# A change to a kernel

A Trainium2 kernel in raw Bass. Each change is traced through the code before it is run; then its result is given, and at the end why.

## The inputs

From the reference program:

~~~python
kernel_name = 'mk_adj_ffn_d1_adj_r2_f0e5ef'
~~~

The reference program's inputs, by name, type and shape:

~~~text
x: float32 [2048, 128]
adj: int32 [2048, 2048]
L0_gnn_positions: float32 [2048, 3]
L0_gnn_curv_feats: float32 [2048, 6]
L0_gnn_W: float32 [128, 128]
L0_gnn_a_l: float32 [8, 16]
L0_gnn_a_r: float32 [8, 16]
L0_gnn_Wc: float32 [8, 6]
L0_gnn_gate: float32 []
L0_ffn_ln1_w: float32 [128]
L0_ffn_ln2_w: float32 [128]
L0_ffn_wq: float32 [128, 128]
L0_ffn_wk: float32 [64, 128]
L0_ffn_wv: float32 [64, 128]
L0_ffn_wo: float32 [128, 128]
L0_ffn_router_w: float32 [8, 128]
L0_ffn_w1: float32 [8, 341, 128]
L0_ffn_w2: float32 [8, 128, 341]
L0_ffn_w3: float32 [8, 341, 128]
~~~

## The kernel

This version passes the check below. Parts that the changes do not touch are left out, as marked.

~~~python
from contextlib import ExitStack
import numpy as np
import concourse.bass as bass
from concourse import mybir
F32 = mybir.dt.float32
F32R = mybir.dt.float32r
BF16 = mybir.dt.bfloat16
I32 = mybir.dt.int32
ALU = mybir.AluOpType
ACT = mybir.ActivationFunctionType
AX = mybir.AxisListType
P = 128
N = 2048
C = 128
NT = N // P
H, D, CF = 8, 16, 6
GI = P // H
GROUPS = N // GI
GPT = P // GI
FR = GI * CF
ER_ROW, CJ_ROW, PAD_ROW, MASK_ROW = FR, FR + H, FR + H + CF, P - GI
HALF = N // 2
LSLOTS = 4
HW = 32
AVG = 4
AVN = AVG * GI
TBANK = [0, 1, 2, 1]
MASKED = 1e9
SLOPE = 0.2
LN_EPS = 1e-5
RMS_EPS = 1e-6
NH, NKV, HD = 4, 2, 32
NREP = NH // NKV
ROPE_BASE = 10000.0
VW = 64
TC = 512
CUT = 1e30
NE, HID = 8, 341
HK = [(0, 128), (128, 128), (256, HID - 256)]
def constants():
    p = np.arange(P)
    c = {}
    c["ident"] = np.eye(P, dtype=np.float32)
    coef = np.zeros((P, P), np.float32)
    i_of, h_of = p // H, p % H
    for r in range(FR):
        coef[r] = 2.0 * (i_of == r // CF)
    for r in range(H):
        coef[ER_ROW + r] = SLOPE / (1 - SLOPE) * (h_of == r)
    coef[CJ_ROW:PAD_ROW] = -1.0
    for r in range(GI):
        coef[MASK_ROW + r] = MASKED * (i_of == r)
    c["coef"] = coef
    gated = np.zeros((P, 2), np.float32)
    gated[:FR, 0] = 1
    gated[CJ_ROW:PAD_ROW, 0] = 1
    gated[:, 1] = 1 - gated[:, 0]
    c["gated"] = gated
    c["headsel"] = (p[:, None] // D == h_of[None, :]).astype(np.float32)
    c["nodesel"] = ((1 - SLOPE) * (i_of[:, None] == np.arange(GI)[None, :])).astype(np.float32)
    inv = 1.0 / ROPE_BASE ** (np.arange(0, HD, 2, dtype=np.float32) / HD)
    freqs = np.outer(np.arange(N, dtype=np.float32), inv)
    emb = np.concatenate([freqs, freqs], axis=-1)
    sign = np.where(np.arange(HD) < HD // 2, -1.0, 1.0).astype(np.float32)
    c["cosT"] = np.tile(np.cos(emb).T, (NH, 1))
    c["sinT"] = np.tile((np.sin(emb) * sign).T, (NH, 1))
    c["causal_ts"] = np.where(p[None, :] > p[:, None], -CUT, 0.0).astype(np.float32)
    c["causal_st"] = c["causal_ts"].T
    c["descend"] = np.tile(np.arange(NE, 0, -1, dtype=np.float32), (P, 1))
    return c
class Names:
    def __init__(self, nc, ctx):
        self.nc, self.ctx = nc, ctx
    def sb(self, name, shape, dt=F32):
        return self.ctx.enter_context(self.nc.sbuf_tensor(name, shape, dt))
    def ps(self, name, shape, dt=F32):
        return self.ctx.enter_context(self.nc.psum_tensor(name, shape, dt))
    def sem(self, name):
        return self.ctx.enter_context(self.nc.semaphore(name))
def chain(engine, semaphore, start=0):
    count = [start]
    def link(instruction):
        instruction.then_inc(semaphore, 1)
        count[0] += 1
        engine.wait_ge(semaphore, count[0])
    return link
def bc(ap, n):
    return ap.rearrange("p (a o) -> p a o", o=1).to_broadcast([ap.shape[0], ap.shape[1], n])
def graph_setup(nc, d, x_sb, values, er08, cj, ci, el08, feat, wlog, ident):
    with ExitStack() as ctx:
        m = Names(nc, ctx)
# ... lines 92 to 117 left out
        def _(sp):
            sp.dma_start(x_sb[:, :, :], d["x"].rearrange("(t p) c -> p t c", p=P)).then_inc(loaded_x, 16)
            for dst, name in ((ident, "ident"), (wt, "WT"), (arl, "a_rl"), (hsel, "headsel"), (nsel, "nodesel"),
                              (val, "curvw"), (coef, "coef"), (gated, "gated"), (ci, "curv_i")):
                sp.dma_start(dst[:, :], d[name]).then_inc(loaded, 16)
            sp.dma_start(gate[:, :], d["gate"].to_broadcast([P, 1])).then_inc(loaded, 16)
            for i in range(GI):
                sp.dma_start(cj[CF * i:CF * i + CF, :], d["curvT"]).then_inc(loaded, 16)
            sp.wait_ge(zeroed, 1)
            for b in range(2):
                sp.dma_start(feat[CJ_ROW:PAD_ROW, b, :], d["curvT"]).then_inc(spread, 16)
            sp.wait_ge(er_done, 4)
            for b in range(2):
                sp.dma_start(feat[ER_ROW:CJ_ROW, b, :], er08[0:H, :]).then_inc(spread, 16)
            sp.wait_ge(spread, 64)
        @block.gpsimd
        def _(pool):
            pool.memset(feat[96:P, :, :], 0.0).then_inc(zeroed, 1)
        @block.vector
        def _(dve):
            link = chain(dve, link_s)
            dve.memset(eps[:, :], LN_EPS).then_inc(fixed, 1)
            link(dve.memset(values[:, :, :, :], 0.0))
            link(dve.memset(values[:, :, :, D:D + 1], 1.0))
            dve.wait_ge(loaded_x, 16)
            link(dve.tensor_reduce(stat[:, 0, :], x_sb[:, :, :], AX.X, ALU.add))
            link(dve.tensor_scalar(stat[:, 1, :], stat[:, 0, :], 1.0 / C, None, ALU.mult))
            dve.tensor_tensor(xc[:, :, :], x_sb[:, :, :], bc(stat[:, 1, :], C), ALU.subtract).then_inc(centred, 1)
            dve.wait_ge(loaded, 16 * (10 + GI))
            for n in range(2):
                dve.tensor_scalar(ar[:, n, :], hsel[:, :], arl[:, n:n + 1], None, ALU.mult).then_inc(ar_ready, 1)
            link(dve.tensor_scalar(gated[:, 0:1], gated[:, 0:1], gate[:, 0:1], None, ALU.mult))
            link(dve.tensor_tensor(gate[:, :], gated[:, 0:1], gated[:, 1:2], ALU.add))
            link(dve.scalar_tensor_tensor(wlog[:, :], val[:, :], gate[:, 0:1], coef[:, :], ALU.mult, ALU.mult))
            dve.wait_ge(squared, 1)
            dve.tensor_reduce(stat[:, 2, :], sq[:, :, :], AX.X, ALU.add).then_inc(var_ready, 1)
            dve.wait_ge(std_ready, 1)
            link(dve.reciprocal(stat[:, 4, :], stat[:, 3, :]))
            dve.tensor_tensor(sq[:, :, :], xc[:, :, :], bc(stat[:, 4, :], C), ALU.mult).then_inc(xn_ready, 1)
            for q in range(4):
                dve.wait_ge(xt_ps, q + 1)
                dve.tensor_copy(xt[:, 512 * q:512 * q + 512], ps[:, q, :]).then_inc(xt_ready, 1)
            for q in range(4):
                dve.wait_ge(h_ps, q + 1)
                dve.tensor_copy(ht[:, 512 * q:512 * q + 512], ps[:, 4 + q, :]).then_inc(h_ready, 1)
            for q in range(4):
                dve.wait_ge(v_ps, q + 1)
                dve.tensor_copy(values[:, 4 * q:4 * q + 4, :, 0:D],
                                ps[:, q, :].rearrange("p (t h e) -> p t h e", t=4, h=H)).then_inc(v_done, 1)
            dve.wait_ge(e_ps, 8)
            dve.tensor_tensor(sq[:, :, :].rearrange("p t (g i) -> p (t g) i", i=GI),
                              ps[:, 0:4, :].rearrange("p q (g i) -> p (q g) i", i=GI),
                              nsel[:, :].rearrange("p (o i) -> p o i", o=1).to_broadcast([P, GROUPS, GI]),
                              ALU.mult).then_inc(el_mul, 1)
            dve.wait_ge(el_mul, 1)
            dve.tensor_reduce(el08[:, :], sq[:, :, :].rearrange("p t (g i) -> p (t g) i", i=GI), AX.X,
                              ALU.add).then_inc(el_done, 1)
        @block.scalar
        def _(act):
            act.wait_ge(centred, 1)
            act.activation(sq[:, :, :], xc[:, :, :], ACT.Square).then_inc(squared, 1)
            act.wait_ge(var_ready, 1)
            act.wait_ge(fixed, 1)
            act.activation(stat[:, 3, :], stat[:, 2, :], ACT.Sqrt, bias=eps[:, 0:1], scale=1.0 / C).then_inc(std_ready, 1)
            for q in range(4):
                act.wait_ge(e_ps, q + 1)
                act.mul(er08[:, 512 * q:512 * q + 512], ps[:, 4 + q, :], 1 - SLOPE).then_inc(er_done, 1)
        @block.tensor
        def _(pe):
            pe.wait_ge(loaded, 16 * (10 + GI))
            pe.wait_ge(xn_ready, 1)
            for q in range(4):
                for k in range(4):
                    mm = pe.transpose(ps[:, q, P * k:P * k + P], sq[:, 4 * q + k, :], ident[:, :])
                mm.then_inc(xt_ps, 1)
            for q in range(4):
                pe.wait_ge(xt_ready, q + 1)
                pe.matmul(ps[:, 4 + q, :], wt[:, :], xt[:, 512 * q:512 * q + 512], start=True, stop=True).then_inc(h_ps, 1)
            for q in range(4):
                for k in range(4):
                    t = 4 * q + k
                    mm = pe.matmul(ps[:, q, P * k:P * k + P], xt[:, P * t:P * t + P], wt[:, :], start=True, stop=True)
                mm.then_inc(v_ps, 1)
            pe.wait_ge(ar_ready, 2)
            pe.wait_ge(h_ready, 4)
            for q in range(4):
                pe.matmul(ps[:, 4 + q, :], ar[:, 0, :], ht[:, 512 * q:512 * q + 512], start=True, stop=True).then_inc(e_ps, 1)
            pe.wait_ge(v_done, 4)
            for q in range(4):
                pe.matmul(ps[:, q, :], ar[:, 1, :], ht[:, 512 * q:512 * q + 512], start=True, stop=True).then_inc(e_ps, 1)
def graph_attention(nc, d, x_sb, values, er08, cj, ci, el08, feat, wlog, ident):
    AHEAD = 2
    with ExitStack() as ctx:
# ... lines 211 to 216 left out
        mx = m.sb("ga_mx", [P, 4, LSLOTS])
# ... lines 218 to 220 left out
        tps = m.ps("ga_tps", [P, 3, 512])
# ... lines 222 to 245 left out
        def tiles(engine, body):
            body(0, True, False)
            with engine.Fori(1, NT - 1) as t:
                body(t, True, True)
            body(NT - 1, False, True)
        def moved(g, q):
            dst = probs_t[:, g // AVG % 2, 4 * q:4 * q + 4, :, GI * (g % AVG):GI * (g % AVG) + GI]
            src = tps[:, TBANK[q], :].rearrange("p (k i h) -> p k h i", k=4, h=H)
            return dst, src
        @block.sync
        def _(sp):
            adj_rows = d["adj"].rearrange("(t p) j -> t p j", p=P)
            def mask_rows(t, g):
                if not (isinstance(t, int) and t == 0 and g < 2):
                    sp.wait_ge(logit_half, 2 * (t * GPT + g - 1))
                sp.dma_start(feat[MASK_ROW:P, g % 2, :], mask[GI * g:GI * g + GI, :]).then_inc(mask_in[g % 2], 16)
            def tile_of_rows(t):
                sp.wait_ge(mask_ready, t + 1)
                if not (isinstance(t, int) and t == NT - 1):
                    nxt = t + 1 if isinstance(t, int) else sp.snap(t + 1)
                    sp.dma_start(adj[:, :], adj_rows[bass.ds(nxt, 1)].rearrange("o p j -> (o p) j")).then_inc(adj_in, 16)
                for g in range(GPT):
                    mask_rows(t, g)
            sp.dma_start(adj[:, :], adj_rows[0]).then_inc(adj_in, 16)
            tile_of_rows(0)
            with sp.Fori(1, NT - 1) as t:
                tile_of_rows(t)
            tile_of_rows(NT - 1)
        @block.vector
        def _(dve):
# ... lines 276 to 281 left out
            def features(t, g):
# ... lines 283 to 286 left out
                dve.tensor_scalar(feat[0:FR, g % 2, :], cj[:, :], ci[0:FR, bass.ds(col, 1)], 0.0,
                                  ALU.subtract, ALU.max).then_inc(feat_ready, 1)
            def add_half(t, g, half):
                s = g % LSLOTS
# ... lines 291 to 297 left out
                dve.tensor_tensor_reduce(part, lps[:, 2 * half:2 * half + 2, :].rearrange("p q n -> p (q n)"), part, 1.0,
                                         -3e38 if half == 0 else mx[:, 0, s:s + 1], ALU.add, ALU.max,
                                         mx[:, half, s:s + 1]).then_inc(max_half, 1)
            def shift(t, g):
                s = g % LSLOTS
                dve.wait_ge(max_half, 2 * (t * GPT + g) + 2)
                dve.tensor_scalar(mx[:, 2, s:s + 1], mx[:, 1, s:s + 1], -0.5 * MASKED, None, ALU.is_gt).then_inc(keep_ready, 1)
                dve.wait_ge(keep_ready, t * GPT + g + 1)
                dve.scalar_tensor_tensor(mx[:, 3, s:s + 1], mx[:, 1, s:s + 1], -1.0, mx[:, 2, s:s + 1],
# ... lines 307 to 324 left out
            for g in range(AHEAD):
# ... lines 326 to 328 left out
                if g == 0:
                    features(0, 2)
            def body(t, ahead, earlier):
                for g in range(GPT):
                    if g == AVG + 1 and earlier:
# ... lines 334 to 350 left out
        def _(act):
            def relu_part(t, g):
                if not (isinstance(t, int) and t == 0 and g < LSLOTS):
                    act.wait_ge(turned, 4 * (t * GPT + g - LSLOTS + 1))
                act.activation(logits[:, g % LSLOTS, :], er08[:, :], ACT.Relu,
                               bias=el08[:, bass.ds(t * GPT + g, 1)]).then_inc(relu_ready, 1)
            def exponent(t, g):
                s = g % LSLOTS
                act.wait_ge(shift_ready, t * GPT + g + 1)
                act.activation(logits[:, s, :], logits[:, s, :], ACT.Exp, bias=mx[:, 3, s:s + 1],
                               scale=mx[:, 2, s:s + 1]).then_inc(probs_ready, 1)
            def move(t, g, q):
                act.wait_ge(turned, 4 * (t * GPT + g) + q + 1)
                if not (isinstance(t, int) and t == 0) and g % AVG == 0:
                    act.wait_ge(av_ready, 2 * t + g // AVG - 1)
                act.copy(*moved(g, q)).then_inc(act_moved, 1)
            def move_av(t, b):
                act.wait_ge(av_ready, 2 * t + b + 1)
                if b == 0 and not (isinstance(t, int) and t == 0):
                    act.wait_ge(out_turned, t)
                act.copy(av_sb[:, :, AVN * b:AVN * b + AVN], av_view).then_inc(av_moved, 1)
            for g in range(AHEAD + 1):
                relu_part(0, g)
            exponent(0, 0)
            def body(t, ahead, earlier):
                for g in range(GPT):
                    if g == AVG and earlier:
                        move_av(t - 1, 1)
                    u, v = divmod(g + 1, GPT)
                    if u == 0 or ahead:
                        exponent(t + u, v)
                    move(t, g, 0)
                    u, v = divmod(g + AHEAD + 1, GPT)
                    if u == 0 or ahead:
                        relu_part(t + u, v)
                    move(t, g, 2)
                    if g == GPT - 1:
                        move_av(t, 0)
            tiles(act, body)
            move_av(NT - 1, 1)
        @block.tensor
        def _(pe):
# ... lines 393 to 434 left out
            def turn_out(t):
                pe.wait_ge(act_moved, 2 * (GPT * t + GPT + AVG + 1) if not (isinstance(t, int) and t == NT - 1) else 2 * GROUPS)
                pe.wait_ge(av_moved, 2 * t + 2)
                for q in range(2):
                    mm = pe.transpose(tps[:, 2, P * q:P * q + P], av_sb[:, q, :], ident[:, :])
                mm.then_inc(out_turned, 1)
            for g in range(AHEAD):
                product(0, g, 0)
                product(0, g, 1)
            def body(t, ahead, earlier):
                for g in range(GPT):
                    u, v = divmod(g + AHEAD, GPT)
# ... lines 447 to 464 left out
            turn_out(NT - 1)
def block_input(nc, d, x_sb, y, ident, qs, ks, vx):
    with ExitStack() as ctx:
        m = Names(nc, ctx)
# ... lines 469 to 472 left out
        ln1 = m.sb("bi_ln1", [P, 1])
        wq = m.sb("bi_wq", [P, 2, NH * HD])
        wk = m.sb("bi_wk", [P, 2, NKV * HD])
        wv = m.sb("bi_wv", [P, NKV * HD])
        cos = m.sb("bi_cos", [P, N])
        sin = m.sb("bi_sin", [P, N])
        rot = m.sb("bi_rot", [P, 2, 2, TC])
        q_hi = m.sb("bi_q_hi", [P, N], F32R)
        q_lo = m.sb("bi_q_lo", [P, N], F32R)
        k_hi = m.sb("bi_k_hi", [NKV * HD, N], F32R)
        k_lo = m.sb("bi_k_lo", [NKV * HD, N], F32R)
        qf = m.sb("bi_qf", [P, N])
        kf = m.sb("bi_kf", [NKV * HD, N])
        ps = m.ps("bi_ps", [P, 8, 512])
        loaded, tables = m.sem("bi_loaded"), m.sem("bi_tables")
# ... lines 488 to 496 left out
        def _(sp):
            sp.dma_start(ln1[:, :], d["ln1"]).then_inc(loaded, 16)
            for k in range(2):
                sp.dma_start(wq[:, k, :], d["wqT"][k]).then_inc(loaded, 16)
                sp.dma_start(wk[:, k, :], d["wkT"][k]).then_inc(loaded, 16)
            sp.dma_start(wv[:, :], d["wvT"]).then_inc(loaded, 16)
            sp.dma_start(cos[:, :], d["cosT"]).then_inc(tables, 16)
            sp.dma_start(sin[:, :], d["sinT"]).then_inc(tables, 16)
            sp.wait_ge(split, 2)
            for g in range(NKV):
                rows = slice(HD * g, HD * g + HD)
                for part, src in enumerate((k_hi, k_hi, k_lo)):
                    sp.dma_start(ks[HD * part:HD * part + HD, g, :].bitcast(F32), src[rows, :].bitcast(F32)).then_inc(stacked, 16)
            sp.wait_ge(split, 4)
            for h in range(NH):
                rows = slice(HD * h, HD * h + HD)
                for part, src in enumerate((q_hi, q_lo, q_hi)):
                    sp.dma_start(qs[HD * part:HD * part + HD, h, :].bitcast(F32), src[rows, :].bitcast(F32)).then_inc(stacked, 16)
            sp.wait_ge(stacked, 16 * 3 * (NKV + NH))
        @block.gpsimd
        def _(pool):
            pool.memset(ks[3 * HD:3 * HD + 1, :, :].bitcast(F32), 1.0).then_inc(fixed, 1)
            pool.wait_ge(fixed, 1)
            pool.memset(vx[:, :, :, :], 0.0).then_inc(fixed, 1)
            pool.wait_ge(fixed, 2)
            pool.memset(vx[:, :, :, HD:HD + 1], 1.0).then_inc(fixed, 1)
        @block.vector
        def _(dve):
            link = chain(dve, link_s)
            link(dve.memset(eps[:, 0:1], LN_EPS))
            link(dve.memset(eps[:, 1:2], RMS_EPS))
            link(dve.tensor_reduce(stat[:, 0, :], x_sb[:, :, :], AX.X, ALU.add))
            link(dve.tensor_scalar(stat[:, 1, :], stat[:, 0, :], 1.0 / C, None, ALU.mult))
            dve.tensor_tensor(y[:, :, :], x_sb[:, :, :], bc(stat[:, 1, :], C), ALU.subtract).then_inc(centred, 1)
            dve.wait_ge(squared, 1)
            dve.tensor_reduce(stat[:, 2, :], sq[:, :, :], AX.X, ALU.add).then_inc(sum_ready, 1)
            dve.wait_ge(std_ready, 1)
            link(dve.reciprocal(stat[:, 4, :], stat[:, 3, :]))
            dve.tensor_tensor(y[:, :, :], y[:, :, :], bc(stat[:, 4, :], C), ALU.mult).then_inc(y_ready, 1)
            dve.wait_ge(squared, 2)
            dve.tensor_reduce(stat[:, 5, :], sq[:, :, :], AX.X, ALU.add).then_inc(sum_ready, 1)
            dve.wait_ge(std_ready, 2)
            link(dve.reciprocal(stat[:, 7, :], stat[:, 6, :]))
            dve.tensor_tensor(sq[:, :, :], y[:, :, :], bc(stat[:, 7, :], C), ALU.mult).then_inc(h_ready, 1)
            dve.wait_ge(loaded, 96)
            for q in range(4):
                dve.wait_ge(ht_ps, q + 1)
                dve.tensor_scalar(ht[:, 512 * q:512 * q + 512], ps[:, q, :], ln1[:, 0:1], None, ALU.mult).then_inc(ht_ready, 1)
            dve.wait_ge(tables, 32)
            for q in range(4):
                cols = slice(512 * q, 512 * q + 512)
                for n, (rows, dst) in enumerate(((NKV * HD, kf), (NH * HD, qf))):
                    bank = 4 * ((q + 1) % 2) + 2 * n
                    u = 2 * q + n
                    dve.wait_ge(qk_ps, u + 1)
                    dve.tensor_tensor(rot[0:rows, n, 0, :], ps[0:rows, bank, :], cos[0:rows, cols], ALU.mult).then_inc(rotated, 1)
                    dve.tensor_tensor(rot[0:rows, n, 1, :], ps[0:rows, bank + 1, :], sin[0:rows, cols], ALU.mult).then_inc(qk_used, 1)
                    dve.wait_ge(rotated, u + 1)
                    dve.wait_ge(qk_used, u + 1)
                    dve.tensor_tensor(dst[:, cols], rot[0:rows, n, 0, :], rot[0:rows, n, 1, :], ALU.add).then_inc(q_done, 1)
                    dve.wait_ge(q_done, u + 1)
            for src, hi, lo in ((kf, k_hi, k_lo), (qf, q_hi, q_lo)):
                last = dve.tensor_copy(hi[:, :], src[:, :]).then_inc(split, 1)
                dve.wait_ge(split, 1 if src is kf else 3)
                dve.tensor_tensor(lo[:, :], src[:, :], hi[:, :].bitcast(F32), ALU.subtract).then_inc(split, 1)
        @block.scalar
        def _(act):
            act.wait_ge(centred, 1)
            act.activation(sq[:, :, :], y[:, :, :], ACT.Square).then_inc(squared, 1)
            act.wait_ge(sum_ready, 1)
            act.activation(stat[:, 3, :], stat[:, 2, :], ACT.Sqrt, bias=eps[:, 0:1], scale=1.0 / C).then_inc(std_ready, 1)
            act.wait_ge(y_ready, 1)
            act.activation(sq[:, :, :], y[:, :, :], ACT.Square).then_inc(squared, 1)
            act.wait_ge(sum_ready, 2)
            act.activation(stat[:, 6, :], stat[:, 5, :], ACT.Sqrt, bias=eps[:, 1:2], scale=1.0 / C).then_inc(std_ready, 1)
            act.wait_ge(fixed, 3)
            for q in range(2):
                act.wait_ge(v_ps, q + 1)
                act.copy(vx[:, 8 * q:8 * q + 8, :, 0:HD],
                         ps[:, 2 * q, :].rearrange("p (t g e) -> p t g e", t=8, g=NKV)).then_inc(v_done, 1)
        @block.tensor
        def _(pe):
            pe.wait_ge(h_ready, 1)
            for q in range(4):
                for k in range(4):
                    mm = pe.transpose(ps[:, q, P * k:P * k + P], sq[:, 4 * q + k, :], ident[:, :])
                mm.then_inc(ht_ps, 1)
            pe.wait_ge(loaded, 96)
            for q in range(4):
                pe.wait_ge(ht_ready, q + 1 if q == 0 else 4)
                for n, w in enumerate((wk, wq)):
                    bank = 4 * ((q + 1) % 2) + 2 * n
                    if q >= 2:
                        pe.wait_ge(qk_used, 2 * (q - 2) + n + 1)
                        pe.wait_ge(rotated, 2 * (q - 2) + n + 1)
                    for r in range(2):
                        mm = pe.matmul(ps[0:w.shape[2], bank + r, :], w[:, r, :], ht[:, 512 * q:512 * q + 512],
                                       start=True, stop=True)
                    mm.then_inc(qk_ps, 1)
            pe.wait_ge(qk_used, 8)
            pe.wait_ge(rotated, 8)
            for q in range(2):
                for k in range(8):
                    t = 8 * q + k
                    mm = pe.matmul(ps[:, 2 * q, 64 * k:64 * k + 64], ht[:, P * t:P * t + P], wv[:, :], start=True, stop=True)
                mm.then_inc(v_ps, 1)
def causal_attention(nc, d, qs, ks, vx, ident, u_sb):
    with ExitStack() as ctx:
        m = Names(nc, ctx)
        probs = m.sb("ca_probs", [P, 3, 2, TC])
        mx = m.sb("ca_mx", [P, NH, NT, 4])
        neg = m.sb("ca_neg", [P, NH, NT])
        negt = m.sb("ca_negt", [2 * NT, NKV, P], F32R)
        identb = m.sb("ca_identb", [P, P], BF16)
        cut = m.sb("ca_cut", [P, 2, P])
        cutb = m.sb("ca_cutb", [P, 2, TC], BF16)
        sps = m.ps("ca_sps", [P, 2, 512])
        tps = m.ps("ca_tps", [P, 2, 2, TC])
        ops = m.ps("ca_ops", [P, 2, TC])
        loaded, fixed, link_s = m.sem("ca_loaded"), m.sem("ca_fixed"), m.sem("ca_link")
        s_ready, s_maxed = m.sem("ca_s_ready"), m.sem("ca_s_maxed")
        neg_ready, neg_turned, neg_copied = m.sem("ca_neg_ready"), m.sem("ca_neg_turned"), m.sem("ca_neg_copied")
        neg_row = m.sem("ca_neg_row")
        t_ready, t_exp = m.sem("ca_t_ready"), m.sem("ca_t_exp")
        pv_done, o_moved = m.sem("ca_pv_done"), m.sem("ca_o_moved")
        block = ctx.enter_context(nc.Block())
        K = 3 * HD
        s_units = [[(h, tt, sc) for h in (2 * g, 2 * g + 1) for tt in range(NT) for sc in range(tt // 4 + 1)]
                   for g in range(NKV)]
        t_units = [[(tc, sj) for tc in range(N // TC) for sj in range(4 * tc + 4)] for g in range(NKV)]
        n_s, n_t = len(s_units[0]), len(t_units[0])
        @block.sync
        def _(sp):
            sp.dma_start(cut[:, 0, :], d["causal_ts"]).then_inc(loaded, 16)
            sp.dma_start(cut[:, 1, :], d["causal_st"]).then_inc(loaded, 16)
            for g in range(NKV):
                sp.wait_ge(neg_copied, g + 1)
                for h in range(2):
                    for t in range(NT):
                        sp.dma_start(qs[K:K + 1, 2 * g + h, P * t:P * t + P].bitcast(F32),
                                     negt[NT * h + t:NT * h + t + 1, g, :].bitcast(F32)).then_inc(neg_row, 16)
        @block.vector
        def _(dve):
            link = chain(dve, link_s)
            dve.wait_ge(loaded, 32)
            dve.tensor_copy(identb[:, :], ident[:, :]).then_inc(fixed, 1)
            link(dve.memset(cutb[:, :, :], 0.0))
            dve.tensor_copy(cutb[:, 0, TC - P:TC], cut[:, 0, :]).then_inc(fixed, 1)
            dve.tensor_copy(cutb[:, 1, 0:P], cut[:, 1, :]).then_inc(fixed, 1)
            link(dve.memset(mx[:, :, :, :], -3e38))
            def maximum(g, i):
                h, tt, sc = s_units[g][i]
                n = g * n_s + i
                w = min(512, P * (tt + 1) - 512 * sc)
                dve.wait_ge(s_ready, n + 1)
                dve.tensor_reduce(mx[:, h, tt, sc:sc + 1], sps[:, n % 2, 0:w], AX.X, ALU.max).then_inc(s_maxed, 1)
            def negate(g):
                dve.wait_ge(s_maxed, (g + 1) * n_s)
                heads = slice(2 * g, 2 * g + 2)
                dve.tensor_reduce(neg[:, heads, :], mx[:, heads, :, :], AX.X, ALU.max, negate=True).then_inc(neg_ready, 1)
                dve.wait_ge(neg_turned, g + 1)
                dve.tensor_copy(negt[:, g, :], sps[0:2 * NT, 0, 0:P]).then_inc(neg_copied, 1)
            def move_out(g, tc):
                dve.wait_ge(pv_done, g * n_t + 2 * (tc + 1) * (tc + 2))
                dve.tensor_copy(u_sb[:, g, TC * tc:TC * tc + TC], ops[:, tc % 2, :]).then_inc(o_moved, 1)
            for i in range(n_s):
                maximum(0, i)
            negate(0)
            for i, (tc, sj) in enumerate(t_units[0]):
                maximum(1, 2 * i)
                maximum(1, 2 * i + 1)
                if sj == 1 and tc:
                    move_out(0, tc - 1)
            negate(1)
            move_out(0, 3)
            for tc in range(4):
                move_out(1, tc)
        @block.scalar
        def _(act):
            for g in range(NKV):
                for i, (tc, sj) in enumerate(t_units[g]):
                    n = g * n_t + i
                    off = max(0, P * sj - TC * tc)
                    act.wait_ge(t_ready, n + 1)
                    if n >= 3:
                        act.wait_ge(pv_done, n - 2)
                    act.activation(probs[:, n % 3, :, off:TC], tps[:, n % 2, :, off:TC], ACT.Exp,
                                   scale=float(np.float32(1) / np.sqrt(np.float32(HD)))).then_inc(t_exp, 1)
        @block.tensor
        def _(pe):
            def by_target(g, i):
                h, tt, sc = s_units[g][i]
                n = g * n_s + i
                w = min(512, P * (tt + 1) - 512 * sc)
                diag = sc == tt // 4
                if n >= 2:
                    pe.wait_ge(s_maxed, n - 1)
                if g and i == 0:
                    pe.wait_ge(neg_copied, g)
                if diag:
                    pe.matmul(sps[:, n % 2, 0:w], identb[:, :], cutb[:, 0, 4 * P - w:4 * P], start=True, stop=False)
                mm = pe.matmul(sps[:, n % 2, 0:w], qs[0:K, h, P * tt:P * tt + P], ks[0:K, g, 512 * sc:512 * sc + w],
                               start=not diag, stop=True)
                mm.then_inc(s_ready, 1)
            def turn_negative(g):
                pe.wait_ge(neg_ready, g + 1)
                pe.transpose(sps[0:2 * NT, 0, 0:P], neg[:, 2 * g:2 * g + 2, :].rearrange("p h t -> p (h t)"),
                             ident[:, :]).then_inc(neg_turned, 1)
            def by_source(g, i):
                tc, sj = t_units[g][i]
                n = g * n_t + i
                off = max(0, P * sj - TC * tc)
                diag = sj >= 4 * tc
                if n >= 2:
                    pe.wait_ge(t_exp, n - 1)
                for h in range(2):
                    if diag:
                        pe.matmul(tps[:, n % 2, h, off:TC], identb[:, :], cutb[:, 1, 0:TC - off], start=True, stop=False)
                    mm = pe.matmul(tps[:, n % 2, h, off:TC], ks[0:K + 1, g, P * sj:P * sj + P],
                                   qs[0:K + 1, 2 * g + h, TC * tc + off:TC * tc + TC], start=not diag, stop=True)
                mm.then_inc(t_ready, 1)
            def values(g, i):
                tc, sj = t_units[g][i]
                n = g * n_t + i
                off = max(0, P * sj - TC * tc)
                last = sj == 4 * tc + 3
                pe.wait_ge(t_exp, n + 1)
                if sj == 0 and 4 * g + tc >= 2:
                    pe.wait_ge(o_moved, 4 * g + tc - 1)
                for h in range(2):
                    mm = pe.matmul(ops[VW * h:VW * h + VW, tc % 2, off:TC], vx[:, sj, g, :], probs[:, n % 3, h, off:TC],
                                   start=(sj == 0), stop=last, skip_group_check=True)
                mm.then_inc(pv_done, 1)
            pe.wait_ge(fixed, 3)
            for i in range(n_s):
                by_target(0, i)
            turn_negative(0)
            for g in range(NKV):
                pe.wait_ge(neg_row, 16 * 2 * NT * (g + 1))
                for i in range(n_t):
                    by_source(g, i)
                    if g == 0:
                        by_target(1, 2 * i)
                        by_target(1, 2 * i + 1)
                    if i:
                        values(g, i - 1)
                values(g, n_t - 1)
                if g == 0:
                    turn_negative(1)
def project(nc, d, y, u_sb):
    with ExitStack() as ctx:
        m = Names(nc, ctx)
        wo = m.sb("pj_wo", [P, 2, 256])
        parts = m.sb("pj_parts", [P, 2, NH, C])
        total = m.sb("pj_total", [P, 2, C])
        rden = m.sb("pj_rden", [P, 2, NH])
        ps = m.ps("pj_ps", [P, 2, NH, 256])
        loaded, made, inverted, scaled, summed, added = (m.sem(f"pj_{n}") for n in
                                                         ("loaded", "made", "inverted", "scaled", "summed", "added"))
        block = ctx.enter_context(nc.Block())
        @block.sync
        def _(sp):
            sp.dma_start(wo[:, :, :], d["woX"]).then_inc(loaded, 16)
        @block.vector
        def _(dve):
            for t in range(NT):
                b = t % 2
                dve.wait_ge(made, t + 1)
                dve.reciprocal(rden[:, b, :], ps[:, b, :, C]).then_inc(inverted, 1)
                dve.wait_ge(inverted, t + 1)
                if t >= 2:
                    dve.wait_ge(summed, t - 1)
                dve.tensor_tensor(parts[:, b, :, :], ps[:, b, :, 0:C], bc(rden[:, b, :], C), ALU.mult).then_inc(scaled, 1)
                dve.wait_ge(scaled, t + 1)
                if t >= 2:
                    dve.wait_ge(added, t - 1)
                dve.tensor_reduce(total[:, b, :], parts[:, b, :, :].rearrange("p h c -> p c h"), AX.X,
                                  ALU.add).then_inc(summed, 1)
                dve.wait_ge(summed, t + 1)
                dve.tensor_tensor(y[:, t, :], y[:, t, :], total[:, b, :], ALU.add).then_inc(added, 1)
        @block.tensor
        def _(pe):
            pe.wait_ge(loaded, 16)
            for t in range(NT):
                if t >= 2:
                    pe.wait_ge(scaled, t - 1)
                for h in range(NH):
                    r = VW * (h % 2)
                    mm = pe.matmul(ps[:, t % 2, 2 * (h % 2) + h // 2, 0:C + 2], u_sb[r:r + VW, h // 2, P * t:P * t + P],
                                   wo[r:r + VW, h // 2, 0:C + 2], start=True, stop=True)
                mm.then_inc(made, 1)
def experts(nc, d, out, x_sb, y, ident):
    UN = len(HK)
    with ExitStack() as ctx:
# ... lines 791 to 804 left out
        w2 = m.sb("ex_w2", [P, 2, UN, C])
        gate = m.sb("ex_gate", [P, 2, TC])
        hid = m.sb("ex_hid", [P, 2, UN, TC])
        aps = m.ps("ex_aps", [P, 2, TC])
        bps = m.ps("ex_bps", [P, 2, TC])
        ops = m.ps("ex_ops", [P, 2, 4, C])
        xps = m.ps("ex_xps", [P, 2, 512])
        loaded, link_s = m.sem("ex_loaded"), m.sem("ex_link")
# ... lines 813 to 823 left out
        NC_ = N // TC
        def pairs(engine, body):
            for b in range(2):
                body(b, b, False)
            with engine.Fori(1, NE // 2) as i:
                for b in range(2):
                    body(2 * i + b, b, True)
        @block.sync
        def _(sp):
            sp.dma_start(ln2[:, :], d["ln2"]).then_inc(loaded, 16)
            sp.dma_start(rw[:, :], d["routerT"]).then_inc(loaded, 16)
            sp.dma_start(desc[:, :], d["descend"]).then_inc(loaded, 16)
            def weights(e, b, earlier):
                if earlier:
                    sp.wait_ge(o_ready, NC_ * (e - 1))
                ex = e if isinstance(e, int) else sp.snap(e)
                one = bass.ds(ex, 1)
                for dst, name in ((w1, "w1T"), (w3, "w3T")):
                    sp.dma_start(dst[:, b, :], d[name][one].rearrange("o c k -> (o c) k")).then_inc(w_in[b], 16)
                for k, (k0, n) in enumerate(HK):
                    sp.dma_start(w2[0:n, b, k, :], d["w2T"][one, k0:k0 + n].rearrange("o k c -> (o k) c")).then_inc(w_in[b], 16)
            pairs(sp, weights)
            out_t = out.rearrange("(t p) c -> p t c", p=P)
            for q in range(NC_):
                sp.wait_ge(combined, 4 * NC_ * (NE - 1) + 4 * (q + 1))
                sp.dma_start(out_t[:, 4 * q:4 * q + 4, :], x_sb[:, 4 * q:4 * q + 4, :]).then_inc(stored, 16)
            sp.wait_ge(stored, 16 * NC_)
        @block.vector
        def _(dve):
            link = chain(dve, link_s)
            link(dve.memset(eps[:, :], RMS_EPS))
            dve.wait_ge(squared, 1)
            dve.tensor_reduce(stat[:, 0, :], sq[:, :, :], AX.X, ALU.add).then_inc(sum_ready, 1)
            dve.wait_ge(std_ready, 1)
            link(dve.reciprocal(stat[:, 2, :], stat[:, 1, :]))
            dve.tensor_tensor(sq[:, :, :], y[:, :, :], bc(stat[:, 2, :], C), ALU.mult).then_inc(f_ready, 1)
            dve.wait_ge(loaded, 48)
            for q in range(4):
                dve.wait_ge(ft_ps, q + 1)
                dve.tensor_scalar(ft[:, 512 * q:512 * q + 512], xps[:, q % 2, :], ln2[:, 0:1], None, ALU.mult).then_inc(ft_ready, 1)
            dve.tensor_tensor(x_sb[:, :, :], x_sb[:, :, :], y[:, :, :], ALU.add).then_inc(x_ready, 1)
            dve.wait_ge(r_ps, 1)
            link(dve.tensor_copy(r[:, 0, :, :], xps[:, 0, 0:NT * NE].rearrange("p (t e) -> p t e", e=NE)))
            link(dve.tensor_reduce(rs[:, 0, :], r[:, 0, :, :], AX.X, ALU.max))
            dve.tensor_tensor(r[:, 1, :, :], r[:, 0, :, :], bc(rs[:, 0, :], NE), ALU.subtract).then_inc(shifted, 1)
            dve.wait_ge(r_exp, 1)
            link(dve.tensor_reduce(rs[:, 1, :], r[:, 2, :, :], AX.X, ALU.add))
            link(dve.reciprocal(rs[:, 2, :], rs[:, 1, :]))
            link(dve.tensor_tensor(pr[:, :, :], r[:, 2, :, :], bc(rs[:, 2, :], NE), ALU.mult))
            marks = desc[:, :].rearrange("p (o e) -> p o e", o=1).to_broadcast([P, NT, NE])
            def first_largest(src, largest, mark, hot):
                link(dve.tensor_reduce(rs[:, largest, :], src, AX.X, ALU.max))
                link(dve.tensor_tensor(r[:, 0, :, :], src, bc(rs[:, largest, :], NE), ALU.is_ge))
                link(dve.tensor_tensor(r[:, 1, :, :], r[:, 0, :, :], marks, ALU.mult))
                link(dve.tensor_reduce(rs[:, mark, :], r[:, 1, :, :], AX.X, ALU.max))
                link(dve.tensor_tensor(r[:, hot, :, :], r[:, 1, :, :], bc(rs[:, mark, :], NE), ALU.is_equal))
            first_largest(pr[:, :, :], 3, 4, 3)
# ... lines 881 to 887 left out
            dve.wait_ge(x_ready, 1)
            def combine(e, tc, no_wait=False):
                dve.wait_ge(o_ready, NC_ * e + tc + 1)
                if not isinstance(e, int) or e:
# ... lines 892 to 913 left out
        def _(act):
            act.activation(sq[:, :, :], y[:, :, :], ACT.Square).then_inc(squared, 1)
            act.wait_ge(sum_ready, 1)
            act.activation(stat[:, 1, :], stat[:, 0, :], ACT.Sqrt, bias=eps[:, 0:1], scale=1.0 / C).then_inc(std_ready, 1)
            act.wait_ge(shifted, 1)
            act.activation(r[:, 2, :, :], r[:, 1, :, :], ACT.Exp).then_inc(r_exp, 1)
            def body(e, b, earlier):
                for tc in range(NC_):
                    for k, (_, n) in enumerate(HK):
                        u = (NC_ * e + tc) * UN + k
                        act.wait_ge(ab_ready, u + 1)
                        if not (isinstance(e, int) and e == 0 and tc * UN + k < 2):
                            act.wait_ge(hid_ready, u - 1)
                        act.activation(gate[0:n, (tc * UN + k) % 2, :], aps[0:n, (tc * UN + k) % 2, :],
                                       ACT.Silu).then_inc(gated, 1)
            pairs(act, body)
        @block.tensor
        def _(pe):
# ... lines 932 to 973 left out
            output(NE - 1, 1, NC_ - 1)
def program(nc, d, out, stop_after=None):
    with ExitStack() as ctx:
        m = Names(nc, ctx)
        x_sb = m.sb("x_sb", [P, NT, C])
        ident = m.sb("ident_sb", [P, P])
        with ExitStack() as gctx:
            g = Names(nc, gctx)
            values = g.sb("g_values", [P, NT, H, HW])
            er08 = g.sb("g_er08", [P, N])
            cj = g.sb("g_cj", [FR, N])
            ci = g.sb("g_ci", [FR, GROUPS])
            el08 = g.sb("g_el08", [P, GROUPS])
            feat = g.sb("g_feat", [P, 2, N])
            wlog = g.sb("g_wlog", [P, P])
            args = (nc, d, x_sb, values, er08, cj, ci, el08, feat, wlog, ident)
            graph_setup(*args)
            graph_attention(*args)
        if stop_after == "graph":
            done = m.sem("dbg")
            block = ctx.enter_context(nc.Block())
            @block.sync
            def _(sp):
                sp.dma_start(out.rearrange("(t p) c -> p t c", p=P), x_sb[:, :, :]).then_inc(done, 16)
                sp.wait_ge(done, 16)
            return
        y = m.sb("y_sb", [P, NT, C])
        with ExitStack() as actx:
            a = Names(nc, actx)
            u_sb = a.sb("u_sb", [P, NKV, N])
            with ExitStack() as qctx:
                q = Names(nc, qctx)
                qs = q.sb("q_stack", [3 * HD + 1, NH, N], F32R)
                ks = q.sb("k_stack", [3 * HD + 1, NKV, N], F32R)
                vx = q.sb("v_values", [P, NT, NKV, VW])
                block_input(nc, d, x_sb, y, ident, qs, ks, vx)
                causal_attention(nc, d, qs, ks, vx, ident, u_sb)
            project(nc, d, y, u_sb)
        experts(nc, d, out, x_sb, y, ident)
def lay_out(x, adj, L0_gnn_positions, L0_gnn_curv_feats, L0_gnn_W, L0_gnn_a_l, L0_gnn_a_r, L0_gnn_Wc, L0_gnn_gate,
# ... lines 1014 to 1019 left out
    curvw[:FR] = np.tile(wc.T, (GI, GI))
    curvw[CJ_ROW:PAD_ROW] = np.tile(wc.T, (1, GI))
# ... lines 1022 to 1043 left out
def kernel(**inputs):
# ... lines 1045 to 1048 left out
    aps = {name: nc.dram_tensor(f"in_{name}", a.shape, mybir.dt.from_np(a.dtype), kind="ExternalInput").ap()
           for name, a in arrays.items()}
    out = nc.dram_tensor("out", (N, C), F32, kind="ExternalOutput").ap()
# ... lines 1052 to 1055 left out
~~~

## The check

Each version is built for the chip and then run in the instruction-level simulator with its race detector on. The run must end, and the outputs must be finite and agree with the reference within bounds. A version can fail by a data race, a semaphore race, a deadlock, NaN or inf, wrong values, a read of memory that it has not written, or a refusal by the build. The simulator fills memory that was never written with NaN and refuses most reads of bytes that still belong to an earlier tile.

## Change 1, to the kernel above

~~~diff
--- before.py
+++ after.py
@@ -35,6 +35,7 @@
 VW = 64
 TC = 512
 CUT = 1e30
+LEAD, RATE = 28, 5
 NE, HID = 8, 341
 HK = [(0, 128), (128, 128), (256, HID - 256)]
 def constants():
@@ -601,12 +602,34 @@
                     mm = pe.matmul(ps[:, 2 * q, 64 * k:64 * k + 64], ht[:, P * t:P * t + P], wv[:, :], start=True, stop=True)
                 mm.then_inc(v_ps, 1)
 def causal_attention(nc, d, qs, ks, vx, ident, u_sb):
+    K = 3 * HD
+    chunks = [(g, tc) for g in range(NKV) for tc in range(N // TC)]
+    tiles_c = TC // P
+    ahead, rows_of = [], {}
+    for c, (g, tc) in enumerate(chunks):
+        for h in (2 * g, 2 * g + 1):
+            for tt in range(tiles_c * tc, tiles_c * tc + tiles_c):
+                for sc in range(tc + 1):
+                    ahead.append((c, h, tt, sc))
+        rows_of[c] = len(ahead)
+    turn_after = {rows_of[c] + 1: c for c in rows_of}
+    steps = []
+    for i, unit in enumerate(ahead):
+        steps.append(unit)
+        if i in turn_after:
+            steps.append((turn_after[i], None, None, None))
+    steps.append((len(chunks) - 1, None, None, None))
+    last_of = {c: max(i for i, u in enumerate(steps) if u[0] == c and u[1] is not None) for c in range(len(chunks))}
+    units = [(c, sj) for c, (g, tc) in enumerate(chunks) for sj in range(tiles_c * (tc + 1))]
+    end_of = {c: max(i for i, u in enumerate(units) if u[0] == c) for c in range(len(chunks))}
+    def due(n):
+        return min(len(steps), LEAD + (RATE * n + 1) // 2)
     with ExitStack() as ctx:
         m = Names(nc, ctx)
         probs = m.sb("ca_probs", [P, 3, 2, TC])
-        mx = m.sb("ca_mx", [P, NH, NT, 4])
-        neg = m.sb("ca_neg", [P, NH, NT])
-        negt = m.sb("ca_negt", [2 * NT, NKV, P], F32R)
+        mx = m.sb("ca_mx", [P, len(chunks), 2, tiles_c, NT // tiles_c])
+        neg = m.sb("ca_neg", [P, len(chunks), 2, tiles_c])
+        negt = m.sb("ca_negt", [2 * tiles_c, len(chunks), P], F32R)
         identb = m.sb("ca_identb", [P, P], BF16)
         cut = m.sb("ca_cut", [P, 2, P])
         cutb = m.sb("ca_cutb", [P, 2, TC], BF16)
@@ -614,27 +637,22 @@
         tps = m.ps("ca_tps", [P, 2, 2, TC])
         ops = m.ps("ca_ops", [P, 2, TC])
         loaded, fixed, link_s = m.sem("ca_loaded"), m.sem("ca_fixed"), m.sem("ca_link")
-        s_ready, s_maxed = m.sem("ca_s_ready"), m.sem("ca_s_maxed")
-        neg_ready, neg_turned, neg_copied = m.sem("ca_neg_ready"), m.sem("ca_neg_turned"), m.sem("ca_neg_copied")
+        s_ready, s_used = m.sem("ca_s_ready"), m.sem("ca_s_used")
+        neg_ready = m.sem("ca_neg_ready")
+        neg_copied = m.sem("ca_neg_copied")
         neg_row = m.sem("ca_neg_row")
         t_ready, t_exp = m.sem("ca_t_ready"), m.sem("ca_t_exp")
         pv_done, o_moved = m.sem("ca_pv_done"), m.sem("ca_o_moved")
         block = ctx.enter_context(nc.Block())
-        K = 3 * HD
-        s_units = [[(h, tt, sc) for h in (2 * g, 2 * g + 1) for tt in range(NT) for sc in range(tt // 4 + 1)]
-                   for g in range(NKV)]
-        t_units = [[(tc, sj) for tc in range(N // TC) for sj in range(4 * tc + 4)] for g in range(NKV)]
-        n_s, n_t = len(s_units[0]), len(t_units[0])
         @block.sync
         def _(sp):
             sp.dma_start(cut[:, 0, :], d["causal_ts"]).then_inc(loaded, 16)
             sp.dma_start(cut[:, 1, :], d["causal_st"]).then_inc(loaded, 16)
-            for g in range(NKV):
-                sp.wait_ge(neg_copied, g + 1)
+            for c, (g, tc) in enumerate(chunks):
+                sp.wait_ge(neg_copied, c + 1)
                 for h in range(2):
-                    for t in range(NT):
-                        sp.dma_start(qs[K:K + 1, 2 * g + h, P * t:P * t + P].bitcast(F32),
-                                     negt[NT * h + t:NT * h + t + 1, g, :].bitcast(F32)).then_inc(neg_row, 16)
+                    dst = qs[K:K + 1, 2 * g + h, TC * tc:TC * tc + TC].rearrange("o (t p) -> (o t) p", p=P)
+                    sp.dma_start(dst.bitcast(F32), negt[tiles_c * h:tiles_c * h + tiles_c, c, :].bitcast(F32)).then_inc(neg_row, 16)
         @block.vector
         def _(dve):
             link = chain(dve, link_s)
@@ -643,106 +661,96 @@
             link(dve.memset(cutb[:, :, :], 0.0))
             dve.tensor_copy(cutb[:, 0, TC - P:TC], cut[:, 0, :]).then_inc(fixed, 1)
             dve.tensor_copy(cutb[:, 1, 0:P], cut[:, 1, :]).then_inc(fixed, 1)
-            link(dve.memset(mx[:, :, :, :], -3e38))
-            def maximum(g, i):
-                h, tt, sc = s_units[g][i]
-                n = g * n_s + i
+            link(dve.memset(mx[:, :, :, :, :], -3e38))
+            def take(n):
+                c, h, tt, sc = steps[n]
+                g, tc = chunks[c]
+                dve.wait_ge(s_ready, n + 1)
+                if h is None:
+                    dve.tensor_copy(negt[:, c, :], sps[0:2 * tiles_c, n % 2, 0:P]).then_inc(s_used, 1)
+                    dve.wait_ge(s_used, n + 1)
+                    dve.sem_inc(neg_copied, 1)
+                    return
                 w = min(512, P * (tt + 1) - 512 * sc)
-                dve.wait_ge(s_ready, n + 1)
-                dve.tensor_reduce(mx[:, h, tt, sc:sc + 1], sps[:, n % 2, 0:w], AX.X, ALU.max).then_inc(s_maxed, 1)
-            def negate(g):
-                dve.wait_ge(s_maxed, (g + 1) * n_s)
-                heads = slice(2 * g, 2 * g + 2)
-                dve.tensor_reduce(neg[:, heads, :], mx[:, heads, :, :], AX.X, ALU.max, negate=True).then_inc(neg_ready, 1)
-                dve.wait_ge(neg_turned, g + 1)
-                dve.tensor_copy(negt[:, g, :], sps[0:2 * NT, 0, 0:P]).then_inc(neg_copied, 1)
-            def move_out(g, tc):
-                dve.wait_ge(pv_done, g * n_t + 2 * (tc + 1) * (tc + 2))
-                dve.tensor_copy(u_sb[:, g, TC * tc:TC * tc + TC], ops[:, tc % 2, :]).then_inc(o_moved, 1)
-            for i in range(n_s):
-                maximum(0, i)
-            negate(0)
-            for i, (tc, sj) in enumerate(t_units[0]):
-                maximum(1, 2 * i)
-                maximum(1, 2 * i + 1)
-                if sj == 1 and tc:
-                    move_out(0, tc - 1)
-            negate(1)
-            move_out(0, 3)
-            for tc in range(4):
-                move_out(1, tc)
+                dve.tensor_reduce(mx[:, c, h - 2 * g, tt - tiles_c * tc, sc:sc + 1], sps[:, n % 2, 0:w], AX.X,
+                                  ALU.max).then_inc(s_used, 1)
+                if n == last_of[c]:
+                    dve.wait_ge(s_used, n + 1)
+                    dve.tensor_reduce(neg[:, c, :, :], mx[:, c, :, :, :], AX.X, ALU.max, negate=True).then_inc(neg_ready, 1)
+            def move_out(c):
+                dve.wait_ge(pv_done, end_of[c] + 1)
+                dve.tensor_copy(u_sb[:, chunks[c][0], TC * chunks[c][1]:TC * chunks[c][1] + TC], ops[:, c % 2, :]).then_inc(o_moved, 1)
+            for n in range(due(0)):
+                take(n)
+            for u, (c, sj) in enumerate(units):
+                for n in range(due(u), due(u + 1)):
+                    take(n)
+                if sj == 1 and c:
+                    move_out(c - 1)
+            move_out(len(chunks) - 1)
         @block.scalar
         def _(act):
-            for g in range(NKV):
-                for i, (tc, sj) in enumerate(t_units[g]):
-                    n = g * n_t + i
-                    off = max(0, P * sj - TC * tc)
-                    act.wait_ge(t_ready, n + 1)
-                    if n >= 3:
-                        act.wait_ge(pv_done, n - 2)
-                    act.activation(probs[:, n % 3, :, off:TC], tps[:, n % 2, :, off:TC], ACT.Exp,
-                                   scale=float(np.float32(1) / np.sqrt(np.float32(HD)))).then_inc(t_exp, 1)
+            for u, (c, sj) in enumerate(units):
+                off = max(0, P * sj - TC * chunks[c][1])
+                act.wait_ge(t_ready, u + 1)
+                if u >= 3:
+                    act.wait_ge(pv_done, u - 2)
+                act.activation(probs[:, u % 3, :, off:TC], tps[:, u % 2, :, off:TC], ACT.Exp,
+                               scale=float(np.float32(1) / np.sqrt(np.float32(HD)))).then_inc(t_exp, 1)
         @block.tensor
         def _(pe):
-            def by_target(g, i):
-                h, tt, sc = s_units[g][i]
-                n = g * n_s + i
+            def by_target(n):
+                c, h, tt, sc = steps[n]
+                g, tc = chunks[c]
+                if n >= 2:
+                    pe.wait_ge(s_used, n - 1)
+                if h is None:
+                    pe.wait_ge(neg_ready, c + 1)
+                    pe.transpose(sps[0:2 * tiles_c, n % 2, 0:P], neg[:, c, :, :].rearrange("p h t -> p (h t)"),
+                                 ident[:, :]).then_inc(s_ready, 1)
+                    return
                 w = min(512, P * (tt + 1) - 512 * sc)
-                diag = sc == tt // 4
-                if n >= 2:
-                    pe.wait_ge(s_maxed, n - 1)
-                if g and i == 0:
-                    pe.wait_ge(neg_copied, g)
+                diag = sc == tc
                 if diag:
-                    pe.matmul(sps[:, n % 2, 0:w], identb[:, :], cutb[:, 0, 4 * P - w:4 * P], start=True, stop=False)
-                mm = pe.matmul(sps[:, n % 2, 0:w], qs[0:K, h, P * tt:P * tt + P], ks[0:K, g, 512 * sc:512 * sc + w],
-                               start=not diag, stop=True)
-                mm.then_inc(s_ready, 1)
-            def turn_negative(g):
-                pe.wait_ge(neg_ready, g + 1)
-                pe.transpose(sps[0:2 * NT, 0, 0:P], neg[:, 2 * g:2 * g + 2, :].rearrange("p h t -> p (h t)"),
-                             ident[:, :]).then_inc(neg_turned, 1)
-            def by_source(g, i):
-                tc, sj = t_units[g][i]
-                n = g * n_t + i
+                    pe.matmul(sps[:, n % 2, 0:w], identb[:, :], cutb[:, 0, TC - w:TC], start=True, stop=False)
+                pe.matmul(sps[:, n % 2, 0:w], qs[0:K, h, P * tt:P * tt + P], ks[0:K, g, 512 * sc:512 * sc + w],
+                          start=not diag, stop=True).then_inc(s_ready, 1)
+            def by_source(u):
+                c, sj = units[u]
+                g, tc = chunks[c]
                 off = max(0, P * sj - TC * tc)
-                diag = sj >= 4 * tc
-                if n >= 2:
-                    pe.wait_ge(t_exp, n - 1)
+                diag = sj >= tiles_c * tc
+                if u >= 2:
+                    pe.wait_ge(t_exp, u - 1)
+                if sj == 0:
+                    pe.wait_ge(neg_row, 32 * (c + 1))
                 for h in range(2):
                     if diag:
-                        pe.matmul(tps[:, n % 2, h, off:TC], identb[:, :], cutb[:, 1, 0:TC - off], start=True, stop=False)
-                    mm = pe.matmul(tps[:, n % 2, h, off:TC], ks[0:K + 1, g, P * sj:P * sj + P],
+                        pe.matmul(tps[:, u % 2, h, off:TC], identb[:, :], cutb[:, 1, 0:TC - off], start=True, stop=False)
+                    mm = pe.matmul(tps[:, u % 2, h, off:TC], ks[0:K + 1, g, P * sj:P * sj + P],
                                    qs[0:K + 1, 2 * g + h, TC * tc + off:TC * tc + TC], start=not diag, stop=True)
                 mm.then_inc(t_ready, 1)
-            def values(g, i):
-                tc, sj = t_units[g][i]
-                n = g * n_t + i
+            def values(u):
+                c, sj = units[u]
+                g, tc = chunks[c]
                 off = max(0, P * sj - TC * tc)
-                last = sj == 4 * tc + 3
-                pe.wait_ge(t_exp, n + 1)
-                if sj == 0 and 4 * g + tc >= 2:
-                    pe.wait_ge(o_moved, 4 * g + tc - 1)
+                pe.wait_ge(t_exp, u + 1)
+                if sj == 0 and c >= 2:
+                    pe.wait_ge(o_moved, c - 1)
                 for h in range(2):
-                    mm = pe.matmul(ops[VW * h:VW * h + VW, tc % 2, off:TC], vx[:, sj, g, :], probs[:, n % 3, h, off:TC],
-                                   start=(sj == 0), stop=last, skip_group_check=True)
+                    mm = pe.matmul(ops[VW * h:VW * h + VW, c % 2, off:TC], vx[:, sj, g, :], probs[:, u % 3, h, off:TC],
+                                   start=(sj == 0), stop=(u == end_of[c]), skip_group_check=True)
                 mm.then_inc(pv_done, 1)
             pe.wait_ge(fixed, 3)
-            for i in range(n_s):
-                by_target(0, i)
-            turn_negative(0)
-            for g in range(NKV):
-                pe.wait_ge(neg_row, 16 * 2 * NT * (g + 1))
-                for i in range(n_t):
-                    by_source(g, i)
-                    if g == 0:
-                        by_target(1, 2 * i)
-                        by_target(1, 2 * i + 1)
-                    if i:
-                        values(g, i - 1)
-                values(g, n_t - 1)
-                if g == 0:
-                    turn_negative(1)
+            for n in range(due(0)):
+                by_target(n)
+            for u in range(len(units)):
+                by_source(u)
+                for n in range(due(u), due(u + 1)):
+                    by_target(n)
+                if u:
+                    values(u - 1)
+            values(len(units) - 1)
 def project(nc, d, y, u_sb):
     with ExitStack() as ctx:
         m = Names(nc, ctx)
~~~

### Trace

1. The hunks, in order.
- New constants `LEAD, RATE = 28, 5`.
- New tables at the head of `causal_attention`: `chunks`, `ahead`, `rows_of`, `turn_after`, `steps`, `last_of`, `units`, `end_of` and `due`.
- `mx`, `neg` and `negt` become indexed by chunk: [P,8,2,4,4], [P,8,2,4] and [8,8,P].
- Semaphores `s_maxed` and `neg_turned` go. `s_used` arrives.
- SP writes row 96 of `qs` per chunk with two DMAs of [4,128] instead of 32 single rows per group, counted on `neg_row`.
- DVE gets `take` and a new `move_out`, using `sps`, `neg_copied` and `ops`.
- ScalarE loops over `units`.
- PE gets `by_target(n)`, `by_source(u)` and `values(u)`, issued by `due`.

2. The tables. `chunks` holds 8 entries, with 8, 16, 24, 32 row units for tc 0..3, so `rows_of` = 8, 24, 48, 80, 88, 104, 128, 160. A turn is inserted after `ahead` index rows_of+1. The turns therefore sit at steps 10, 27, 52, 85, 94, 111, 136, and the appended one at 167. `len(steps)` = 168. `last_of[0]` = 7 and `last_of[7]` = 166. `units` has 4, 8, 12, 16 per group, 80 in all, starting at u = 0, 4, 12, 24, 40, 44, 52, 64.

3. Is every turn issued on PE before the source unit that needs it? `by_source(u)` comes after `due(u)` steps. The values are due(0)=28>10, due(4)=38>27, due(12)=58>52, due(24)=88>85, due(40)=128>94, due(44)=138>111, due(52)=158>136, due(64)=168>167. No deadlock arises from a turn placed too late.

4. The `sps` ring. PE at step n waits `s_used, n - 1`, so step n-2, the previous holder of bank n%2, has been read. DVE waits `s_ready, n + 1` before reading. A turn takes the same ring slot: at n=10 it writes sps[0:8, 0, 0:128], waiting s_used 9 and `neg_ready, 1`. DVE issues the `neg` reduction right after take(7), behind `dve.wait_ge(s_used, n + 1)`, i.e. 8. Step 8 and 9 takes follow it. For c=7, last_of=166 and the turn is 167; PE waits neg_ready 8, issued by DVE after take(166), with nothing waiting on 167. This closes.

5. `mx` contents. The linked memset fills -3e38, and only sc 0..tc are written. The `neg` reduction over [P,2,4,4] along X gives [P,2,4]. The wait on s_used n+1 covers all reductions of that engine, because the counter only has one source queue and strict FIFO applies to VectorE. Transposing "p h t -> p (h t)" gives row 4h+t, which matches `negt[tiles_c * h:...]`. Values are right.

6. `neg_copied`. DVE copies to `negt`, waits `s_used, n + 1`, then does `dve.sem_inc(neg_copied, 1)`. A sequencer-level increment alone is not a completion signal, but the wait before it is met by the copy's own increment. This is ordered.

7. The value side. `values(u)` waits t_exp u+1. ScalarE waits `pv_done, u - 2` for probs slot u%3, which frees unit u-3. PE waits `t_exp, u - 1` for tps slot u%2. For ops, chunk c uses bank c%2 and waits `o_moved, c - 1`, meaning chunk c-2 has been moved. DVE `move_out(c-1)` waits end_of[c-1]+1.

8. Can DVE and PE block each other there? At c=1, DVE reaches move_out(0) at u=5, after takes up to due(6)=43. It waits pv_done 4, from values(3), issued in PE iteration u=4. PE needs DVE only for s_used at steps already taken by then. At c=2, values(12) waits o_moved 1, long since due. No cycle.

9. The new DMA shape. `dst` is qs[96:97, ...] rearranged to `(o t) p`, [4,128], whose leading dim walks 128-element blocks inside partition 96. Is that legal? Per the Trainium skill's DMA rules, the DGE takes the partition from dim 0 and applies the later steps inside the row. That warning speaks of non-leading dims that step partitions. Here it is the leading dim that does not step a partition, a case the rule does not settle. The element names are in range (TC*tc+511 < 2048), and counts match the source. How the builder treats the merged size-1 dim is not printed, so a refusal remains possible and is not shown.

10. `neg_row` counts. SP loop: `sp.wait_ge(neg_copied, c + 1)`, then two DMAs of +16 each. PE waits `neg_row, 32 * (c + 1)` at sj==0. Can chunk c+1's DMAs be in flight before PE has seen chunk c's count? SP itself never waits on `neg_row`, so only PE's own order could hold them back.

11. First trip. PE issues steps 0..27 before by_source(0), and step 27 is turn 1. DVE takes 0..27 likewise, with no wait on `neg_row`. So neg_copied can reach 2 and SP can issue chunk 1's two DMAs before PE executes `wait_ge(neg_row, 32)`. Four DMAs may then feed the semaphore, and 32 can be made of increments from chunk 1 while chunk 0's row is still landing.

12. Does queue order rescue it? All four DMAs come from SP. The Trainium skill's DMA page says completion is not FIFO per issuing engine, and that two DMAs in flight sharing a semaphore let a wait pass before the earlier has landed. All four have the same shape, but each SDMA engine finishes independently. So the wait can be met by different increments.

13. The other chunks. Turn 2 (52) is issued in iteration u=9 (due(10)=53), after by_source(4) waited 64: ordered. Turn 3 (85) is issued in u=22 (due(23)=86), after the wait of u=12. Turn 4 (94) is issued in u=26, after u=24. Turn 5 (111) is issued in u=33 (due(34)=113), before chunk 4's wait of 160 at u=40: the same fault. Turn 6 (136) is issued in u=43 (due(44)=138), before chunk 5's wait at u=44: again. Turn 7 (167) is issued in u=55, after u=52.

14. The old text, compared: group 1's DMAs needed `turn_negative(1)`, issued only after PE had passed `neg_row` 1024, so each wait had only its own increments outstanding. The lookahead of 28 steps removed that ordering. In real time 17 steps usually outlast a DMA, so the values may well come out right, yet no wait enforces it, and the race detector looks at ordering.

15. Weighing. The ring, probabilities, `ops` and the turn placement hold. The fault is the shared `neg_row` with chunks 0/1, 4/5 and 5/6 unordered against PE's waits, present on every schedule as a missing order. The unordered read of qs row 96 is its consequence, and the wait is met first. The leading-dim rearrange is a lesser doubt, as a build refusal. Forecast: the race detector stops at the `neg_row` wait of 32.

Verdict before the run: it fails with a semaphore race (chance of passing: 17 in 100).

### Result

The version was refused by the build.

~~~text
AssertionError: Cannot rearrange SBTensorHandle or PSumTensorHandle across different partitions
  line 1060, in kernel: program(nc, aps, out)
  line 1018, in program: causal_attention(nc, d, qs, ks, vx, ident, u_sb)
  line 647, in causal_attention: @block.sync
  line 654, in _: dst = qs[K:K + 1, 2 * g + h, TC * tc:TC * tc + TC].rearrange("o (t p) -> (o t) p", p=P)
~~~

## Trying a fix

The message refuses the `rearrange` in `dst = qs[K:K + 1, ...]`, a line that the change added; step 9 left this refusal as a lesser doubt. The slice has one partition, 96, and 512 columns. `"o (t p) -> (o t) p"` merges t with the partition dim, so the view would be [4, 128] with four leading rows inside one partition, and the build rejects it. The source really spans four partitions, so a repair must name both sides partition by partition: one [1, 128] DMA per tile, as before the change, eight per chunk. PE's count becomes 8 * 16 = 128 per chunk. Steps 11 and 13 found a second fault behind it: unordered `neg_row` increments. Making SP wait for the earlier chunks' 128 * c orders them at their source.

~~~diff
--- before.py
+++ after.py
@@ -651,7 +651,11 @@
             for c, (g, tc) in enumerate(chunks):
                 sp.wait_ge(neg_copied, c + 1)
+                if c:
+                    sp.wait_ge(neg_row, 32 * tiles_c * c)
                 for h in range(2):
-                    dst = qs[K:K + 1, 2 * g + h, TC * tc:TC * tc + TC].rearrange("o (t p) -> (o t) p", p=P)
-                    sp.dma_start(dst.bitcast(F32), negt[tiles_c * h:tiles_c * h + tiles_c, c, :].bitcast(F32)).then_inc(neg_row, 16)
+                    for t in range(tiles_c):
+                        col = TC * tc + P * t
+                        sp.dma_start(qs[K:K + 1, 2 * g + h, col:col + P].bitcast(F32),
+                                     negt[tiles_c * h + t:tiles_c * h + t + 1, c, :].bitcast(F32)).then_inc(neg_row, 16)
         @block.vector
         def _(dve):
@@ -724,5 +728,5 @@
                     pe.wait_ge(t_exp, u - 1)
                 if sj == 0:
-                    pe.wait_ge(neg_row, 32 * (c + 1))
+                    pe.wait_ge(neg_row, 32 * tiles_c * (c + 1))
                 for h in range(2):
                     if diag:
~~~

The row DMA has the form that the passing kernel used, and row 4h + t goes to column TC * tc + P * t. Chunk c adds its 128 only after SP has seen 128 * c, so PE's wait counts increments that all precede later ones. SP waits only on its own DMAs there, so no cycle arises. The total is 1024, half of the old count. The remaining risk is code the build had not reached, chiefly `dve.sem_inc` and the five-dimensional memset of `mx`. Chance of passing: 77 in 100.

The patched version passed the check.

The run confirms that the patched version builds and passes; it was not run on a chip. The patch cures the refusal and orders the counts, though no run tested SP's new wait alone. It gives up the two merged DMAs per chunk and any overlap of one chunk's row DMAs with the next's. "must name both sides partition by partition" is too strong: the message refuses only the merge. "half of the old count" is false: the old total was also 1024.

## Why change 1 failed

An SBUF access takes its partitions from dim 0, so a free dimension cannot be merged into it; the build's assertion enforces this while the SP block is traced, before any order of events matters. Before the change, each row was a plain slice of one partition on both sides, with no rearrange. Whether the checker would have reported the shared `neg_row` count was not run.

On a chip. The build refuses this version, so no program exists and nothing reaches a chip.

The trace in hindsight. Step 9 went wrong. It quoted the rearrange, saw that the leading dimension walks blocks inside partition 96, and then left the matter as "a case the rule does not settle". The Trainium skill's SBUF page says that an operand's partitions come from dim 0 alone, stepping exactly one row of the tensor. That is written for compute engines, and the DMA rule that step 9 itself quotes also takes the partition from dim 0. Four entries of dim 0 inside one partition contradict that layout.

Step 15 then ranked the semaphore first, although a refusal while building comes before every race. Steps 11 and 13 recount correctly: turns 1, 5 and 6 are issued before the wait of the preceding chunk. In the patched version SP waits for the earlier chunks' full count, so each chunk's increments come after those that PE's wait for the preceding chunk counts.

Step 14 names the wrong count. In the old code `turn_negative(1)` stood at the end of the g = 0 pass, behind the wait `16 * 2 * NT * (g + 1)` = 512, and 1024 is the wait that comes after it. Its conclusion that the old waits were ordered still holds.

Step 5 rests on strict FIFO for completion, but the reductions are covered by the full count of `s_used` at n + 1, which needs no such order.

Step 8 names `s_used` as all that PE needs from DVE. `by_source(4)` also needs `neg_copied` 2, through SP's DMAs, but DVE takes that turn, step 27, before its loop over `units`, so the conclusion holds.

To carry over. When a change rearranges an SBUF or PSUM tensor, check whether the rearrange merges a free dimension into the partition dimension, and settle that before weighing any race, since a refusal by the build comes first.
